# A change to a kernel

A Trainium2 kernel in Tile. Each change is traced through the code before it is run; then its result is given, and at the end why.

## The inputs

From the reference program:

~~~python
kernel_name = 'mk_hybrid_d1_jaxref_r4_fc7ed8'
~~~

The reference program's inputs, by name, type and shape:

~~~text
L0_attn_a_query: float32 [2, 1024, 512]
L0_attn_a_Wq: float32 [512, 512]
L0_attn_a_Wk: float32 [512, 512]
L0_attn_a_Wv: float32 [512, 512]
L0_attn_a_Wout: float32 [512, 512]
L0_attn_a_lambda_q1: float32 [16]
L0_attn_a_lambda_k1: float32 [16]
L0_attn_a_lambda_q2: float32 [16]
L0_attn_a_lambda_k2: float32 [16]
L0_attn_a_rms_weight: float32 [32]
L0_attn_b_ln_w: float32 [512]
L0_attn_b_ln_b: float32 [512]
L0_attn_b_W_in: float32 [512, 1536]
L0_attn_b_b_in: float32 [1536]
L0_attn_b_W_out: float32 [512, 512]
L0_attn_b_b_out: float32 [512]
L0_ffn_router_w: float32 [8, 512]
L0_ffn_down_w: float32 [8, 16, 512]
L0_ffn_up_w: float32 [8, 512, 16]
~~~

## The kernel

This version passes the check below. Parts that the changes do not touch are left out, as marked.

~~~python
import math
from contextlib import ExitStack
import numpy as np
import concourse.bass as bass
import concourse.tile as tile
from concourse import mybir
from concourse.masks import make_identity
from concourse._compat import with_exitstack
F32 = mybir.dt.float32
AF = mybir.ActivationFunctionType
ALU = mybir.AluOpType
AX = mybir.AxisListType
PSUM = bass.MemoryType.PSUM
P = 128
NB, T, E = 2, 1024, 512
NT = NB * T
JT = T // P
NTILE = NT // P
EC = E // P
NH, HD = 16, 16
NQ = 4
NE, NI = 8, 16
LAMBDA_INIT = 0.8 - 0.6 * math.exp(-0.3 * 12)
EPS = 1e-5
NEG = -1e30
def constants():
    f = np.float32
    t = np.arange(T, dtype=f)
    def tiled(a):
        return np.ascontiguousarray(a.reshape(JT, P, -1).transpose(1, 0, 2).reshape(P, -1))
    inv = (f(1.0) / np.power(f(10000.0), np.arange(0, HD, 2, dtype=f) / f(HD))).astype(f)
    fr = np.outer(t, inv).astype(f)
    rope_a = np.concatenate([tiled(np.cos(fr)), tiled(np.sin(fr)), tiled(-np.sin(fr))], axis=1).astype(f)
    rot = E // 2
    inv = (f(1.0) / np.power(f(10000.0), np.arange(0, rot, 2, dtype=f) / f(rot))).astype(f)
    fr = (t[:, None] * inv[None, :]).astype(f)
    rope_b = np.concatenate([tiled(np.cos(fr)), tiled(np.sin(fr))], axis=1).astype(f)
    x = np.linspace(0.0, 1.0, T // 2 + 1)
    taps = np.fft.irfft(np.exp(-0.5 * (x / 0.15) ** 2), n=T)
    lag = (128 * np.arange(JT)[None, :, None] + np.arange(P)[None, None, :] - np.arange(P)[:, None, None]) % T
    filt_k = taps[lag].reshape(P, JT * P).astype(f)
    tri = np.tile(np.tril(np.ones((NE, NE), f), -1).reshape(1, -1), (P, 1))
    return {"c_rope_a": rope_a, "c_rope_b": rope_b, "c_filt": filt_k, "c_tri": tri}
@with_exitstack
def hybrid_layer_kernel(ctx: ExitStack, tc: tile.TileContext, i: dict, out: bass.AP):
# ... lines 46 to 48 left out
    const = ctx.enter_context(tc.tile_pool(name="const", bufs=1))
    stat = ctx.enter_context(tc.tile_pool(name="stat", bufs=4))
    x_dram = i["query"].rearrange("b (j p) e -> p (b j) e", p=P)
    out_v = out.rearrange("b (j p) e -> p (b j) e", p=P)
    ident = const.tile([P, P], F32, tag="ident", name="ident")
    make_identity(nc, ident)
    def rsqrt(v, n, key):
        r0 = stat.tile([P, n], F32, tag=f"r0_{n}", name=f"r0_{key}")
        nc.scalar.activation(r0, v, AF.Ln)
        nc.scalar.activation(r0, r0, AF.Exp, scale=-0.5)
        t = stat.tile([P, n], F32, tag=f"rt_{n}", name=f"rt_{key}")
        nc.vector.scalar_tensor_tensor(t, v, -0.5, r0, ALU.mult, ALU.mult)
        nc.vector.tensor_mul(t, t, r0)
        r = stat.tile([P, n], F32, tag=f"rr_{n}", name=f"rr_{key}")
        nc.vector.scalar_tensor_tensor(r, t, 1.5, r0, ALU.add, ALU.mult)
        return r
    def norm_stats(srcs, key):
        n = len(srcs)
        mv = stat.tile([P, n, 2], F32, tag=f"mv_{n}", name=f"mv_{key}")
        for k, s in enumerate(srcs):
            st = stat.tile([P, 6], F32, tag="bnst", name=f"bn_{key}_{k}")
            nc.vector.bn_stats(st, s)
            nc.vector.bn_aggr(mv[:, k, :], st)
        v = stat.tile([P, n], F32, tag=f"var_{n}", name=f"var_{key}")
        nc.vector.tensor_scalar_add(v, mv[:, :, 1], EPS)
        return mv, rsqrt(v, n, key)
    def normalize(dst, src, mv, rstd, k):
        nc.vector.tensor_scalar(
            dst, src, mv[:, k, 0:1], rstd[:, k : k + 1], ALU.subtract, ALU.mult
        )
    PLACE = [4, 5, 6, 7, 3, 2, 1, 0]
    late = ctx.enter_context(ExitStack())
    with ExitStack() as sa:
        keep = sa.enter_context(tc.tile_pool(name="keep", bufs=1))
        a_sb = [keep.tile([P, JT, E], F32, tag=f"a{b}", name=f"a_{b}") for b in range(NB)]
        wrms = keep.tile([P, 1], F32, tag="wrms", name="wrms")
        neg_lam = keep.tile([P, 1], F32, tag="neg_lam", name="neg_lam")
        with ExitStack() as sp:
            early = ExitStack()
            wa = early.enter_context(tc.tile_pool(name="wa", bufs=1, side="right"))
            proj = early.enter_context(tc.tile_pool(name="proj", bufs=2, side="right"))
            big = sp.enter_context(tc.tile_pool(name="big", bufs=1))
            tally = sp.enter_context(tc.tile_pool(name="tally", bufs=2))
            work = sp.enter_context(tc.tile_pool(name="work", bufs=2))
            ps_s = sp.enter_context(tc.tile_pool(name="ps_s", bufs=3, space=PSUM))
            ps_m = sp.enter_context(tc.tile_pool(name="ps_m", bufs=2, space=PSUM))
            def misc(name):
                return ps_m.tile([P, 512], F32, tag="misc", name=name)
            def spare(name):
                return ps_s.tile([P, 2, 512], F32, tag="s", name=name)[:, 0, :]
            xin = {}
            def load_x(n):
                xin[n] = proj.tile([P, E], F32, tag="xin", name=f"xin_{n}", bufs=4)
                nc.sync.dma_start(xin[n], x_dram[:, n, :])
            for n in range(4):
                load_x(n)
            rope_a = wa.tile([P, 3, JT, HD // 2], F32, tag="rope_a", name="rope_a_sb")
            nc.sync.dma_start(rope_a, i["c_rope_a"].rearrange("p (s j f) -> p s j f", s=3, j=JT))
            wqkv = wa.tile([P, EC, NQ, 384], F32, tag="wqkv", name="wqkv")
            for qt in range(NQ):
                for w, name in enumerate(("Wq", "Wk", "Wv")):
                    nc.sync.dma_start(
                        wqkv[:, :, qt, w * P : (w + 1) * P],
                        i[name][:, qt * P : (qt + 1) * P].rearrange("(c p) f -> p c f", p=P),
                    )
                if qt == 0:
                    for n in range(4, JT):
                        load_x(n)
            for k in range(4):
                nc.sync.dma_start(wrms[32 * k : 32 * k + 32, :], i["rms_weight"].rearrange("(p o) -> p o", o=1))
            lam_in = wa.tile([P, 4, HD], F32, tag="lam_in", name="lam_in")
            for k, name in enumerate(("lambda_q1", "lambda_q2", "lambda_k1", "lambda_k2")):
                nc.sync.dma_start(lam_in[:, k, :], i[name].partition_broadcast(P))
            wdr = const.tile([P, EC, P + NE], F32, tag="wdr", name="wdr_sb")
            nc.sync.dma_start(wdr, i["w_dr"].rearrange("(c p) f -> p c f", p=P))
            wup = const.tile([P, E], F32, tag="wup", name="wup_sb")
            nc.sync.dma_start(wup, i["w_up"])
            tri = const.tile([P, NE, NE], F32, tag="tri", name="tri_sb")
            nc.sync.dma_start(tri, i["c_tri"].rearrange("p (e f) -> p e f", e=NE))
            mask = big.tile([P, T], F32, tag="mask", name="mask")
            nc.gpsimd.memset(mask, 0.0)
            nc.gpsimd.affine_select(
                out=mask[:, T - P : T],
                in_=mask[:, T - P : T],
# ... lines 133 to 139 left out
            for k in range(2):
                qp = wa.tile([P, 16, 32], F32, tag=f"qkpad{k}", name=f"qkpad{k}")
                nc.gpsimd.memset(qp, 0.0)
                qkpads.append(qp)
            vals = [big.tile([P, JT, P], F32, tag=f"v{k}", name=f"v{k}") for k in range(3)]
            lp = wa.tile([P, 2, HD], F32, tag="lp", name="lp")
            nc.vector.tensor_mul(lp, lam_in[:, 0:2, :], lam_in[:, 2:4, :])
            ls = wa.tile([P, 2], F32, tag="ls", name="ls")
# ... lines 148 to 154 left out
            def norm(b, g):
                xs = [xin[b * JT + 2 * g + k] for k in range(2)]
                mv, rstd = norm_stats(xs, f"a{b}_{g}")
                for k in range(2):
                    normalize(xs[k], xs[k], mv, rstd, k)
            def spread(b, j, bank):
                if j == 0:
                    xnT[b] = wa.tile([P, EC, T], F32, tag="xnT", name=f"xnT_{b}")
                xt = xin[b * JT + j]
                tp = bank(f"xnTp_{b}_{j}")
                for c in range(EC):
                    nc.tensor.transpose(tp[:, c * P : (c + 1) * P], xt[:, c * P : (c + 1) * P], ident)
                nc.scalar.copy(xnT[b][:, :, j * P : (j + 1) * P], tp.rearrange("p (c q) -> p c q", c=EC))
            qkT = {}
            COS, SIN, NSIN = range(3)
            def project(b, qt, j, bank, lo=0, hi=384):
                pp = bank(f"qkv_{b}_{qt}_{j}_{lo}")
                for c in range(EC):
                    nc.tensor.matmul(
                        pp[:, lo:hi],
                        xnT[b][:, c, j * P : (j + 1) * P],
                        wqkv[:, c, qt, lo:hi],
                        start=(c == 0),
                        stop=(c == EC - 1),
                    )
                if hi == 384:
                    nc.scalar.copy(vals[(b * NQ + qt) % 3][:, j, :], pp[:, 256:384])
                if lo == 256:
                    return
                key = f"{b}_{qt}_{j}"
                raw = proj.tile([P, 16, HD // 2, 2], F32, tag="raw", name=f"raw_{key}")
                nc.scalar.copy(raw, pp[:, 0:256].rearrange("p (g f s) -> p g f s", g=16, s=2))
                cos = rope_a[:, COS, j, None, :, None].to_broadcast([P, 16, HD // 2, 2])
                sin = rope_a[:, SIN, j, None, :].to_broadcast([P, 16, HD // 2])
                nsin = rope_a[:, NSIN, j, None, :].to_broadcast([P, 16, HD // 2])
                rb = proj.tile([P, 16, HD // 2, 2], F32, tag="rb", name=f"rb_{key}")
                nc.gpsimd.tensor_mul(rb[:, :, :, 0], raw[:, :, :, 1], nsin)
                nc.gpsimd.tensor_mul(rb[:, :, :, 1], raw[:, :, :, 0], sin)
                nc.gpsimd.tensor_mul(raw, raw, cos)
                nc.gpsimd.tensor_add(
                    qkpads[j % 2][:, :, 0:HD],
                    raw.rearrange("p g f s -> p g (f s)"),
                    rb.rearrange("p g f s -> p g (f s)"),
                )
            def turn(b, qt, j, bank):
                if j == 0:
                    qkT[b, qt] = big.tile([P, 2, 2, T], F32, tag="qkT", name=f"qkT_{b}_{qt}", bufs=2)
                tp = bank(f"qkTp_{b}_{qt}_{j}")
                qp = qkpads[j % 2]
                for c in range(4):
                    nc.tensor.transpose(
                        tp[:, c * P : (c + 1) * P],
                        qp[:, 4 * c : 4 * c + 4, :].rearrange("p g f -> p (g f)"),
                        ident,
                    )
                nc.scalar.copy(
                    qkT[b, qt][:, :, :, j * P : (j + 1) * P], tp.rearrange("p (s k q) -> p s k q", s=2, k=2)
                )
            PHASES = []
            for h in range(2):
                for e in range(4):
                    PHASES.append([(h, 7 - e, 5 * h + e, 0)] + ([(h, e - 1, 5 * h + e, 1)] if e else []))
            PHASES.insert(4, [(0, 3, 4, 1), (1, 3, 9, 1)])
            NP = len(PHASES)
            units = [(b, qt, blk) for b in range(NB) for qt in range(NQ) for blk in range(2)]
            NU = len(units)
            least, sums = {}, {}
            weights, turned = {}, {}
            held = {}
            def scores(n, ph):
                b, qt, blk = units[n]
                t = qkT[b, qt]
                rows = PHASES[ph]
                if ph == 0:
                    least[n] = tally.tile([P, 10, 2, 2], F32, tag="least", name=f"least_{n}")
                    sums[n] = [
                        tally.tile([P, 10, 2], F32, tag=f"sums{mm}", name=f"sums{mm}_{n}")
                        for mm in range(2)
                    ]
                    nc.gpsimd.memset(sums[n][0], 1.0)
                key = f"{n}_{ph}"
                s = [ps_s.tile([P, T], F32, tag="s", name=f"s{mm}_{key}") for mm in range(2)]
                ps = [
                    work.tile([P, T], F32, tag=f"p{mm}", name=f"p{mm}_{key}", bufs=(4, 2)[mm])
                    for mm in range(2)
                ]
                pieces, spans, at = [], [], 0
                for h, j, e, side in rows:
                    w = P * (j + 1)
                    spans.append((at, w, e, side))
                    for s0 in range(0, w, 512):
                        pieces.append((h, j, at + s0, s0, min(512, w - s0)))
                    at += w
                assert at == T
                for h, j, c0, s0, w in pieces:
                    for mm in range(2):
                        r0 = 64 * h + 32 * mm
                        nc.tensor.matmul(
                            s[mm][:, c0 : c0 + w],
                            t[r0 : r0 + HD, 0, blk, j * P : (j + 1) * P],
                            t[r0 : r0 + HD, 1, blk, s0 : s0 + w],
                            start=True,
                            stop=True,
                        )
                held[n, ph] = s, ps, spans
            def exponentials(n, ph):
                s, ps, spans = held[n, ph]
                for mm in range(2):
                    for c0, w, e, side in spans:
                        low = least[n][:, e, side, mm : mm + 1]
                        sv = s[mm][:, c0 : c0 + w]
                        nc.vector.tensor_tensor_reduce(
                            sv, sv, mask[:, T - w : T], -(HD**-0.5), 3.0e38, ALU.add, ALU.min, low
                        )
                    for c0, w, e, side in spans:
                        low = least[n][:, e, side, mm : mm + 1]
                        sv = s[mm][:, c0 : c0 + w]
                        nc.scalar.activation(
                            ps[mm][:, c0 : c0 + w],
                            sv,
                            AF.Exp,
                            bias=low,
                            scale=-1.0,
                            accum_out=sums[n][mm][:, e, side : side + 1],
                        )
            def join(n, ph):
                _, ps, spans = held.pop((n, ph))
                key = f"{n}_{ph}"
                (e0, i0), (e1, i1) = spans[0][2:], spans[-1][2:]
                if len(spans) == 1:
                    pick = (slice(None), slice(e0, e0 + 1), i0)
                elif e0 == e1:
                    pick = (slice(None), e0, slice(0, 2))
                else:
                    pick = (slice(None), slice(e0, e1 + 1, e1 - e0), 1)
                ratio = tally.tile([P, 2], F32, tag="ratio", name=f"ratio_{key}", bufs=4)
                rv = ratio[:, 0 : len(spans)]
                nc.vector.reciprocal(rv, sums[n][1][pick])
                nc.vector.scalar_tensor_tensor(rv, sums[n][0][pick], neg_lam, rv, ALU.mult, ALU.mult)
                for k, (c0, w, e, side) in enumerate(spans):
                    nc.vector.scalar_tensor_tensor(
                        ps[0][:, c0 : c0 + w],
                        ps[1][:, c0 : c0 + w],
                        ratio[:, k : k + 1],
                        ps[0][:, c0 : c0 + w],
                        ALU.mult,
                        ALU.add,
                    )
                weights[n, ph] = ps[0]
            def transpose(n, ph, half):
                if half == 0:
                    dt = work.tile([P, JT, P], F32, tag="dt", name=f"dt_{n}_{ph}", bufs=7)
                    k = 0
                    for h, j, _, _ in PHASES[ph]:
                        for kk in range(j + 1):
                            turned[n, h, j, kk] = (dt, k)
                            k += 1
                    weights[n, ph] = (weights[n, ph], dt)
                d, dt = weights[n, ph]
                tp = misc(f"dtp_{n}_{ph}_{half}")
                for k in range(4):
                    c0 = 512 * half + k * P
                    nc.tensor.transpose(tp[:, k * P : (k + 1) * P], d[:, c0 : c0 + P], ident)
                nc.scalar.copy(dt[:, 4 * half : 4 * half + 4, :], tp.rearrange("p (k q) -> p k q", k=4))
            def weigh(n, h):
                b, qt, blk = units[n]
                po = misc(f"po_{n}_{h}")
                col = 32 * (2 * blk + h)
                order = [[(7 - g, k) for k in range(8 - g)] + [(g, k) for k in range(g + 1)] for g in range(4)]
                for step in range(JT + 1):
                    for g in range(4):
                        j, k = order[g][step]
                        dt, at = turned[n, h, j, k]
                        c0 = 0 if j >= 4 else P
                        nc.tensor.matmul(
                            po[32 * g : 32 * g + 32, c0 : c0 + P],
                            vals[(b * NQ + qt) % 3][:, k, col : col + 32],
                            dt[:, at, :],
                            start=(k == 0),
                            stop=(k == j),
                            tile_position=(0, 32 * g),
                        )
                oT = work.tile([P, 2 * P], F32, tag="oT", name=f"oT_{n}_{h}")
                nc.scalar.copy(oT, po[:, 0 : 2 * P])
                turned[n, h] = oT
            def finish(n, h):
                key = f"{n}_{h}"
                oT = turned[n, h]
                tp = misc(f"oTp_{key}")
                for k in range(2):
                    nc.tensor.transpose(tp[:, k * P : (k + 1) * P], oT[:, k * P : (k + 1) * P], ident)
                turned[n, h] = tp
            def place(n, h):
                b, qt, blk = units[n]
                key = f"{n}_{h}"
                tp = turned[n, h]
                rec = tally.tile([P, 5, 2], F32, tag="rec", name=f"rec_{key}")
                nc.vector.reciprocal(rec, sums[n][0][:, 5 * h : 5 * h + 5, :])
                col = 32 * (4 * qt + 2 * blk + h)
                for side in range(2):
                    nc.vector.tensor_mul(
                        a_sb[b][:, 4 * side : 4 * side + 4, col : col + 32],
                        tp[:, side * P : (side + 1) * P].rearrange("p (g f) -> p g f", g=4),
                        rec[:, side : side + 4, side, None].to_broadcast([P, 4, 32]),
                    )
            small, large = {}, {}
            def at(which, t, what, *args):
                which.setdefault(t, []).append((what, args))
            def do(which, t):
                for what, args in which.pop(t, ()):
                    what(*args)
            for n in range(NU):
                t = n * NP
                nxt = n // 2 + 1
                if nxt < NB * NQ:
                    b, qt = divmod(nxt, NQ)
                    for k, (t_in, t_turn, t_v) in enumerate(((0, 3, 3), (1, 4, 4), (4, 6, 6), (5, 8, 8))):
                        j = 4 * (n % 2) + k
                        if qt == 0:
                            if j % 2 == 0:
                                for q in range(2):
                                    at(large, t + t_in - 12 + q, load_x, b * JT + j + q)
                                at(large, t + t_in - 4, norm, b, j // 2)
                            at(small, t + t_in - 1, spread, b, j, misc)
                        at(large, t + t_in, project, b, qt, j, misc, 0, 256)
                        at(large, t + t_v, project, b, qt, j, misc, 256, 384)
                        at(small, t + t_turn, turn, b, qt, j, misc)
                for h, (t_sum, t_end) in enumerate(((7, 8), (NP + 2, NP + 3))):
                    at(large, t + t_sum, weigh, n, h)
                    at(small, t + t_end, finish, n, h)
                    at(large, t + t_end, place, n, h)
            ordered = {mybir.EngineType.PE, mybir.EngineType.DVE, mybir.EngineType.Activation}
            with tc.manual_schedule(engines=ordered):
                for j in range(JT):
                    if j % 2 == 0:
                        norm(0, j // 2)
                    spread(0, j, spare)
                for j in range(JT + 1):
                    if j < JT:
                        project(0, 0, j, spare)
                    if j >= 1:
                        turn(0, 0, j - 1, spare)
                for t in range(NU * NP + 4):
                    now, last, old = (divmod(t - k, NP) if 0 <= t - k < NU * NP else None for k in range(3))
                    if now:
                        scores(*now)
# ... lines 401 to 409 left out
                    if t == (NU - 2) * NP:
                        early.close()
                        xpool = late.enter_context(
                            tc.tile_pool(name="xpool", bufs=1, side="right", reuse_waits="tile")
                        )
                        x_sb = xpool.tile([P, NTILE, E], F32, tag="x", name="x_sb")
                        for g in range(4):
                            nc.sync.dma_start(x_sb[:, 4 * g : 4 * g + 4, :], x_dram[:, 4 * g : 4 * g + 4, :])
                        mixw = sa.enter_context(
                            tc.tile_pool(name="mixw", bufs=1, side="right", reuse_waits="tile")
                        )
                        filt = mixw.tile([P, JT, P], F32, tag="filt", name="filt_sb")
                        nc.sync.dma_start(filt, i["c_filt"].rearrange("p (d q) -> p d q", d=JT))
                        wout = mixw.tile([P, EC, E], F32, tag="wout", name="wout_sb")
                        nc.sync.dma_start(wout, i["Wout"].rearrange("(c p) f -> p c f", p=P))
                        for c in range(EC):
                            nc.gpsimd.tensor_scalar_mul(wout[:, c, :], wout[:, c, :], wrms)
                assert not small and not large
        with ExitStack() as sb:
            wb = sb.enter_context(tc.tile_pool(name="wb", bufs=1, reuse_waits="tile"))
            work = sb.enter_context(tc.tile_pool(name="workb", bufs=2, reuse_waits="tile"))
            ps_w = sb.enter_context(tc.tile_pool(name="ps_w", bufs=6, space=PSUM))
            ps_t = sb.enter_context(tc.tile_pool(name="ps_t", bufs=2, space=PSUM))
            def load_b(name, src, shape):
                t = wb.tile(shape, F32, tag=name, name=f"{name}_sb")
                nc.sync.dma_start(t, src)
                return t
            win = wb.tile([P, EC, 3 * E], F32, tag="win", name="win_sb")
            for c in range(EC):
                nc.sync.dma_start(win[:, c, :], i["W_in"][c * P : (c + 1) * P, :])
            lnw = load_b("lnw", i["ln_w"].rearrange("(c p) -> p c", p=P), [P, EC])
            lnb = load_b("lnb", i["ln_b"].rearrange("(c p) -> p c", p=P), [P, EC])
            rope_b = load_b(
                "rope_b", i["c_rope_b"].rearrange("p (s j f) -> p s j f", s=2, j=JT), [P, 2, JT, E // 4]
            )
            wob = load_b("wob", i["W_out"].rearrange("(c p) f -> p c f", p=P), [P, EC, E])
            bias = wb.tile([P, 3 * E], F32, tag="bias", name="bias_sb")
            nc.sync.dma_start(bias, i["b_in"].partition_broadcast(P))
            bout = wb.tile([P, E], F32, tag="bout", name="bout_sb")
            nc.sync.dma_start(bout, i["b_out"].partition_broadcast(P))
            one = wb.tile([P, 1], F32, tag="one", name="one")
            nc.gpsimd.memset(one, 1.0)
            def wide(name):
                return ps_w.tile([P, 512], F32, tag="wide", name=name)
            def w2k(name, tag, bufs=2):
                return work.tile([P, E], F32, tag=tag, name=name, bufs=bufs)
            def transposed(dst, src, key):
                tp = ps_t.tile([P, 512], F32, tag="tp", name=f"tp_{key}")
                for c in range(EC):
                    nc.tensor.transpose(tp[:, c * P : (c + 1) * P], src[:, c * P : (c + 1) * P], ident)
                nc.scalar.copy(dst, tp.rearrange("p (c q) -> p c q", c=EC))
            def moments(n, key):
                st = stat.tile([P, 6], F32, tag="bnst", name=f"bn_{key}")
                nc.vector.bn_stats(st, x_sb[:, n, :])
                mv = stat.tile([P, 2], F32, tag="mv", name=f"mv_{key}")
                nc.vector.bn_aggr(mv, st)
                return mv
            ys, yns, yTs = {}, {}, {}
            def filtered(n):
                b, j = divmod(n, JT)
                y = wide(f"y_{n}")
                for k in range(JT):
                    nc.tensor.matmul(
                        y, filt[:, (j - k) % JT, :], a_sb[b][:, PLACE[k], :], start=(k == 0), stop=(k == JT - 1)
                    )
                sq = w2k(f"sq_{n}", "sq", bufs=1)
                nc.scalar.activation(sq, y, AF.Square)
                ms = stat.tile([P, NH], F32, tag="ms", name=f"ms_{n}")
# ... lines 478 to 481 left out
                nc.vector.tensor_mul(
                    yns[n].rearrange("p (h f) -> p h f", h=NH),
                    y.rearrange("p (h f) -> p h f", h=NH),
                    r[:, :, None].to_broadcast([P, NH, 2 * HD]),
                )
            def mixed(n):
                yT = work.tile([P, EC, P], F32, tag="yT", name=f"yT_{n}", bufs=1)
                transposed(yT, yns[n], f"y{n}")
                yTs[n] = yT
            def projected(n):
                z = wide(f"z_{n}")
                for c in range(EC):
                    nc.tensor.matmul(z, yTs[n][:, c, :], wout[:, c, :], start=(c == 0), stop=(c == EC - 1))
                nc.vector.tensor_add(x_sb[:, n, :], x_sb[:, n, :], z)
            scales, xns, xTs, hidden, acts = {}, {}, {}, {}, {}
            def expert_norm(ns, which):
                key = f"f{which}_{ns[0]}"
                g = len(ns)
                mv = stat.tile([P, g, 2], F32, tag=f"mv_{g}", name=f"mv_{key}")
                for k, n in enumerate(ns):
                    st = stat.tile([P, 6], F32, tag="bnst", name=f"bn_{key}_{k}")
                    nc.vector.bn_stats(st, x_sb[:, n, :])
                    nc.vector.bn_aggr(mv[:, k, :], st)
                v = stat.tile([P, g], F32, tag=f"var_{g}", name=f"var_{key}")
                nc.vector.tensor_scalar_add(v, mv[:, :, 1], EPS)
                r = rsqrt(v, g, key)
                if g == 1:
                    xns[n] = w2k(f"xn_{key}", "xn")
                    nc.vector.tensor_scalar(xns[n], x_sb[:, n, :], mv[:, 0, 0:1], r, ALU.subtract, ALU.mult)
                    return
                shift = stat.tile([P, g], F32, tag=f"shift_{g}", name=f"shift_{key}")
                nc.vector.scalar_tensor_tensor(shift, mv[:, :, 0], -1.0, r, ALU.mult, ALU.mult)
                for k, n in enumerate(ns):
                    scales[n] = r[:, k : k + 1], shift[:, k : k + 1]
            def expert_turn(ns, which):
                for n in ns:
                    if n in scales:
                        r, shift = scales.pop(n)
                        xns[n] = w2k(f"xn_g{n}", "xn")
                        nc.scalar.activation(xns[n], x_sb[:, n, :], AF.Identity, bias=shift, scale=r)
                    key = f"f{which}_{n}"
                    xTs[n] = work.tile([P, EC, P], F32, tag="fxT", name=f"xT_{key}", bufs=4)
                    transposed(xTs[n], xns.pop(n), key)
            def expert_hidden(ns, which):
                key = f"f{which}_{ns[0]}"
                hidden[key] = banks = []
                for k0 in range(0, len(ns), 2):
                    part = ns[k0 : k0 + 2]
                    hr = wide(f"hr_{key}_{k0}")[:, 0 : len(part) * (P + NE)]
                    hr = hr.rearrange("p (k f) -> p k f", k=len(part))
                    for k, n in enumerate(part):
                        xT = xTs.pop(n)
                        for c in range(EC):
                            nc.tensor.matmul(
                                hr[:, k, :], xT[:, c, :], wdr[:, c, :], start=(c == 0), stop=(c == EC - 1)
                            )
                    banks.append((slice(k0, k0 + len(part)), hr[:, :, 0:P], hr[:, :, P : P + NE]))
            def expert_gate(ns, which):
                key = f"f{which}_{ns[0]}"
                g = len(ns)
                banks = hidden.pop(key)
                sg = work.tile([P, 4, P], F32, tag="sg", name=f"sg_{key}")[:, 0:g, :]
                mx = stat.tile([P, g], F32, tag=f"mx_{g}", name=f"mx_{key}")
                w = stat.tile([P, g, NE], F32, tag=f"gw_{g}", name=f"gw_{key}")
                for ks, h, logits in banks:
                    nc.vector.tensor_scalar_max(sg[:, ks, :], h, -88.0)
                    nc.vector.tensor_reduce(mx[:, ks], logits, AX.X, ALU.max)
                    nc.vector.tensor_sub(
                        w[:, ks, :], logits, mx[:, ks, None].to_broadcast([P, ks.stop - ks.start, NE])
                    )
                nc.scalar.activation(w, w, AF.Exp)
                nc.scalar.activation(sg, sg, AF.Exp, scale=-1.0)
                nc.scalar.activation(sg, sg, AF.Ln, bias=one)
                nc.scalar.activation(sg, sg, AF.Exp, scale=-1.0)
                sm = stat.tile([P, g], F32, tag=f"sm_{g}", name=f"sm_{key}")
                nc.vector.tensor_reduce(sm, w, AX.X, ALU.add)
                nc.vector.reciprocal(sm, sm)
                nc.vector.tensor_mul(w, w, sm[:, :, None].to_broadcast([P, g, NE]))
                other = w[:, :, None, :].to_broadcast([P, g, NE, NE])
                own = w[:, :, :, None].to_broadcast([P, g, NE, NE])
                both = work.tile([P, 2, 4, NE, NE], F32, tag="xn", name=f"ranks_{key}")
                gt, eq = both[:, 0, 0:g], both[:, 1, 0:g]
                nc.vector.tensor_tensor(gt, other, own, ALU.is_gt)
                nc.vector.tensor_tensor(eq, other, own, ALU.is_equal)
                nc.vector.tensor_mul(eq, eq, tri[:, None, :, :].to_broadcast([P, g, NE, NE]))
                nc.vector.tensor_add(gt, gt, eq)
                rank = stat.tile([P, g, NE], F32, tag=f"rank_{g}", name=f"rank_{key}")
                nc.vector.tensor_reduce(rank, gt, AX.X, ALU.add)
                gate = stat.tile([P, g, NE], F32, tag=f"gate_{g}", name=f"gate_{key}")
# ... lines 571 to 573 left out
                sgv = sg.rearrange("p k (e f) -> p k e f", e=NE)
                nc.vector.tensor_mul(sgv, sgv, gate[:, :, :, None].to_broadcast([P, g, NE, NI]))
                acts[key] = sg
            def expert_back(ns, which):
                key = f"f{which}_{ns[0]}"
                g = len(ns)
                sg = acts.pop(key)
                tp = ps_t.tile([P, 4, P], F32, tag="tp", name=f"atp_{key}")[:, 0:g, :]
                for k in range(g):
                    nc.tensor.transpose(tp[:, k, :], sg[:, k, :], ident)
                aT = work.tile([P, 4, P], F32, tag="aT", name=f"aT_{key}", bufs=1)[:, 0:g, :]
                nc.scalar.copy(aT, tp)
                acts[key] = aT
            def expert_up(ns, which):
                key = f"f{which}_{ns[0]}"
                aT = acts.pop(key)
                for k, n in enumerate(ns):
                    po = wide(f"po_{key}_{k}")
                    nc.tensor.matmul(po, aT[:, k, :], wup, start=True, stop=True)
                    nc.vector.tensor_add(x_sb[:, n, :], x_sb[:, n, :], po)
                    if which == 1:
                        nc.sync.dma_start(out_v[:, n, :], x_sb[:, n, :])
            def prepare():
                lnb_w = work.tile([P, EC, P], F32, tag="hT", name="lnb_w", bufs=1)
                nc.vector.tensor_copy(lnb_w, lnb[:, :, None].to_broadcast([P, EC, P]))
                for s in range(3):
                    pb = wide(f"pbias_{s}")
                    for c in range(EC):
                        nc.tensor.matmul(
                            pb, lnb_w[:, c, :], win[:, c, s * E : (s + 1) * E], start=(c == 0), stop=(c == EC - 1)
                        )
                    nc.vector.tensor_add(bias[:, s * E : (s + 1) * E], bias[:, s * E : (s + 1) * E], pb)
                for c in range(EC):
                    nc.gpsimd.tensor_scalar_mul(win[:, c, :], win[:, c, :], lnw[:, c : c + 1])
            hns, hTs, qkvs, QTs, acc, wss = {}, {}, {}, {}, {}, {}
            def attn_norm(n):
                key = f"b{n}"
                mv = moments(n, key)
                v = stat.tile([P, 2], F32, tag="var_b", name=f"var_{key}")
# ... lines 613 to 622 left out
            def attn_turn(n):
                hTs[n] = work.tile([P, EC, P], F32, tag="hT", name=f"hT_b{n}", bufs=1)
                transposed(hTs[n], hns.pop(n), f"b{n}")
            def rope(t, j, key):
                left = t[:, 0 : E // 2].rearrange("p (f s) -> p f s", s=2)
                cos = rope_b[:, 0, j, :, None].to_broadcast([P, E // 4, 2])
                sin = rope_b[:, 1, j, :]
                ra = work.tile([P, E // 4, 2], F32, tag="ra", name=f"ra_{key}")
                rb = work.tile([P, E // 4, 2], F32, tag="rb", name=f"rb_{key}")
                nc.vector.tensor_mul(ra, left, cos)
                nc.vector.scalar_tensor_tensor(rb[:, :, 0], left[:, :, 1], -1.0, sin, ALU.mult, ALU.mult)
                nc.gpsimd.tensor_mul(rb[:, :, 1], left[:, :, 0], sin)
                nc.gpsimd.tensor_add(left, ra, rb)
            def attn_qkv(n, s):
                b, j = divmod(n, JT)
                key = f"{'qkv'[s]}{n}"
                if s == 2:
                    n2 = stat.tile([P, 1], F32, tag="n2", name=f"n2_{n}")
# ... lines 641 to 652 left out
                if s == 2:
                    nc.gpsimd.tensor_mul(t, t, qkvs[n, 1])
                    if j == 0:
                        acc[b] = work.tile([P, E], F32, tag="acc", name=f"acc_{b}", bufs=1)
# ... lines 657 to 659 left out
            def attn_q(n):
                QTs[n] = work.tile([P, EC, P], F32, tag="QT", name=f"QT_{n}", bufs=9)
                transposed(QTs[n], qkvs[n, 0], f"q{n}")
            def attn_sum(b):
                pc = wide(f"pc_{b}")
                for c in range(EC):
                    nc.tensor.matmul(pc[:, c : c + 1], acc[b][:, c * P : (c + 1) * P], one, start=True, stop=True)
                col = stat.tile([P, EC], F32, tag="acol", name=f"acol_{b}")
                nc.vector.tensor_copy(col, pc[:, 0:EC])
                wss[b] = work.tile([P, EC, E], F32, tag="ws", name=f"ws_{b}", bufs=1)
                for c in range(EC):
                    nc.vector.tensor_scalar_mul(wss[b][:, c, :], wob[:, c, :], col[:, c : c + 1])
            def attn_out(n):
                py = wide(f"py_{n}")
                for c in range(EC):
                    nc.tensor.matmul(py, QTs[n][:, c, :], wss[n // JT][:, c, :], start=(c == 0), stop=(c == EC - 1))
                nc.vector.tensor_add(x_sb[:, n, :], x_sb[:, n, :], py)
# ... lines 677 to 680 left out
                    def due(what, lag, *args, listed=False):
                        n = t - lag
                        if 0 <= n < NTILE:
                            what([n] if listed else n, *args)
# ... lines 685 to 755 left out
def kernel(**inputs):
# ... lines 757 to 771 left out
    args = {
        k[3:]: nc.dram_tensor(k, a.shape, mybir.dt.from_np(a.dtype), kind="ExternalInput").ap()
        for k, a in arrays.items()
    }
    out = nc.dram_tensor("out_dram", (NB, T, E), F32, kind="ExternalOutput").ap()
# ... lines 777 to 781 left out
~~~

## The check

Each version is built for the chip and then run in the instruction-level simulator with its race detector on. The run must end, and the outputs must be finite and agree with the reference within bounds. A version can fail by a data race, a semaphore race, a deadlock, NaN or inf, wrong values, a read of memory that it has not written, or a refusal by the build. The simulator fills memory that was never written with NaN and refuses most reads of bytes that still belong to an earlier tile. Tile gives a tile its slot at its first write; tiles of one tag take their slots in the order in which the code first writes them, while other ready work may be reordered; a deadlock over slots is found when the kernel is built.

## Change 1, to the kernel above

~~~diff
--- before.py
+++ after.py
@@ -76,7 +76,7 @@
         nc.vector.tensor_scalar(
             dst, src, mv[:, k, 0:1], rstd[:, k : k + 1], ALU.subtract, ALU.mult
         )
-    PLACE = [4, 5, 6, 7, 3, 2, 1, 0]
+    PLACE = [2, 7, 6, 5, 4, 3, 1, 0]
     late = ctx.enter_context(ExitStack())
     with ExitStack() as sa:
         keep = sa.enter_context(tc.tile_pool(name="keep", bufs=1))
@@ -210,11 +210,13 @@
                 nc.scalar.copy(
                     qkT[b, qt][:, :, :, j * P : (j + 1) * P], tp.rearrange("p (s k q) -> p s k q", s=2, k=2)
                 )
+            def entry(h, j):
+                return 2 * PLACE[j] + h
             PHASES = []
-            for h in range(2):
-                for e in range(4):
-                    PHASES.append([(h, 7 - e, 5 * h + e, 0)] + ([(h, e - 1, 5 * h + e, 1)] if e else []))
-            PHASES.insert(4, [(0, 3, 4, 1), (1, 3, 9, 1)])
+            for e in range(4):
+                for h in range(2):
+                    PHASES.append([(h, 7 - e)] + ([(1 - h, e - 1)] if e else []))
+            PHASES.append([(0, 3), (1, 3)])
             NP = len(PHASES)
             units = [(b, qt, blk) for b in range(NB) for qt in range(NQ) for blk in range(2)]
             NU = len(units)
@@ -226,12 +228,10 @@
                 t = qkT[b, qt]
                 rows = PHASES[ph]
                 if ph == 0:
-                    least[n] = tally.tile([P, 10, 2, 2], F32, tag="least", name=f"least_{n}")
+                    least[n] = tally.tile([P, 16, 2], F32, tag="least", name=f"least_{n}")
                     sums[n] = [
-                        tally.tile([P, 10, 2], F32, tag=f"sums{mm}", name=f"sums{mm}_{n}")
-                        for mm in range(2)
+                        tally.tile([P, 16], F32, tag=f"sums{mm}", name=f"sums{mm}_{n}") for mm in range(2)
                     ]
-                    nc.gpsimd.memset(sums[n][0], 1.0)
                 key = f"{n}_{ph}"
                 s = [ps_s.tile([P, T], F32, tag="s", name=f"s{mm}_{key}") for mm in range(2)]
                 ps = [
@@ -239,14 +239,14 @@
                     for mm in range(2)
                 ]
                 pieces, spans, at = [], [], 0
-                for h, j, e, side in rows:
+                for h, j in rows:
                     w = P * (j + 1)
-                    spans.append((at, w, e, side))
+                    spans.append((at, w, entry(h, j)))
                     for s0 in range(0, w, 512):
-                        pieces.append((h, j, at + s0, s0, min(512, w - s0)))
+                        pieces.append((s0, h, j, at + s0, min(512, w - s0)))
                     at += w
                 assert at == T
-                for h, j, c0, s0, w in pieces:
+                for s0, h, j, c0, w in sorted(pieces):
                     for mm in range(2):
                         r0 = 64 * h + 32 * mm
                         nc.tensor.matmul(
@@ -260,14 +260,14 @@
             def exponentials(n, ph):
                 s, ps, spans = held[n, ph]
                 for mm in range(2):
-                    for c0, w, e, side in spans:
-                        low = least[n][:, e, side, mm : mm + 1]
+                    for c0, w, e in spans:
+                        low = least[n][:, e, mm : mm + 1]
                         sv = s[mm][:, c0 : c0 + w]
                         nc.vector.tensor_tensor_reduce(
                             sv, sv, mask[:, T - w : T], -(HD**-0.5), 3.0e38, ALU.add, ALU.min, low
                         )
-                    for c0, w, e, side in spans:
-                        low = least[n][:, e, side, mm : mm + 1]
+                    for c0, w, e in spans:
+                        low = least[n][:, e, mm : mm + 1]
                         sv = s[mm][:, c0 : c0 + w]
                         nc.scalar.activation(
                             ps[mm][:, c0 : c0 + w],
@@ -275,23 +275,19 @@
                             AF.Exp,
                             bias=low,
                             scale=-1.0,
-                            accum_out=sums[n][mm][:, e, side : side + 1],
+                            accum_out=sums[n][mm][:, e : e + 1],
                         )
             def join(n, ph):
                 _, ps, spans = held.pop((n, ph))
                 key = f"{n}_{ph}"
-                (e0, i0), (e1, i1) = spans[0][2:], spans[-1][2:]
-                if len(spans) == 1:
-                    pick = (slice(None), slice(e0, e0 + 1), i0)
-                elif e0 == e1:
-                    pick = (slice(None), e0, slice(0, 2))
-                else:
-                    pick = (slice(None), slice(e0, e1 + 1, e1 - e0), 1)
+                entries = [e for _, _, e in spans]
+                step = entries[-1] - entries[0] or 1
+                pick = (slice(None), slice(entries[0], entries[-1] + 1, step))
                 ratio = tally.tile([P, 2], F32, tag="ratio", name=f"ratio_{key}", bufs=4)
                 rv = ratio[:, 0 : len(spans)]
                 nc.vector.reciprocal(rv, sums[n][1][pick])
                 nc.vector.scalar_tensor_tensor(rv, sums[n][0][pick], neg_lam, rv, ALU.mult, ALU.mult)
-                for k, (c0, w, e, side) in enumerate(spans):
+                for k, (c0, w, _) in enumerate(spans):
                     nc.vector.scalar_tensor_tensor(
                         ps[0][:, c0 : c0 + w],
                         ps[1][:, c0 : c0 + w],
@@ -305,7 +301,7 @@
                 if half == 0:
                     dt = work.tile([P, JT, P], F32, tag="dt", name=f"dt_{n}_{ph}", bufs=7)
                     k = 0
-                    for h, j, _, _ in PHASES[ph]:
+                    for h, j in PHASES[ph]:
                         for kk in range(j + 1):
                             turned[n, h, j, kk] = (dt, k)
                             k += 1
@@ -316,16 +312,28 @@
                     c0 = 512 * half + k * P
                     nc.tensor.transpose(tp[:, k * P : (k + 1) * P], d[:, c0 : c0 + P], ident)
                 nc.scalar.copy(dt[:, 4 * half : 4 * half + 4, :], tp.rearrange("p (k q) -> p k q", k=4))
-            def weigh(n, h):
+            PARTS = [
+                (0, 3, [[(0, 7, 0)], [(1, 7, 0)], [(0, 6, 0), (0, 0, P)], [(1, 6, 0), (1, 0, P)]]),
+                (
+                    3,
+                    8,
+                    [
+                        [(0, 5, 0), (0, 3, P)],
+                        [(1, 5, 0), (1, 3, P)],
+                        [(0, 4, 0), (0, 2, P), (0, 1, 2 * P)],
+                        [(1, 4, 0), (1, 2, P), (1, 1, 2 * P)],
+                    ],
+                ),
+            ]
+            def weigh(n, part):
                 b, qt, blk = units[n]
-                po = misc(f"po_{n}_{h}")
-                col = 32 * (2 * blk + h)
-                order = [[(7 - g, k) for k in range(8 - g)] + [(g, k) for k in range(g + 1)] for g in range(4)]
-                for step in range(JT + 1):
-                    for g in range(4):
-                        j, k = order[g][step]
+                _, _, groups = PARTS[part]
+                po = misc(f"po_{n}_{part}")
+                order = [[(h, j, c0, k) for h, j, c0 in g for k in range(j + 1)] for g in groups]
+                for blocks in zip(*order):
+                    for g, (h, j, c0, k) in enumerate(blocks):
                         dt, at = turned[n, h, j, k]
-                        c0 = 0 if j >= 4 else P
+                        col = 32 * (2 * blk + h)
                         nc.tensor.matmul(
                             po[32 * g : 32 * g + 32, c0 : c0 + P],
                             vals[(b * NQ + qt) % 3][:, k, col : col + 32],
@@ -334,29 +342,31 @@
                             stop=(k == j),
                             tile_position=(0, 32 * g),
                         )
-                oT = work.tile([P, 2 * P], F32, tag="oT", name=f"oT_{n}_{h}")
-                nc.scalar.copy(oT, po[:, 0 : 2 * P])
-                turned[n, h] = oT
-            def finish(n, h):
-                key = f"{n}_{h}"
-                oT = turned[n, h]
-                tp = misc(f"oTp_{key}")
-                for k in range(2):
-                    nc.tensor.transpose(tp[:, k * P : (k + 1) * P], oT[:, k * P : (k + 1) * P], ident)
-                turned[n, h] = tp
-            def place(n, h):
+                full = P * (part + 1)
+                oT = work.tile([P, 3 * P], F32, tag="oT", name=f"oT_{n}_{part}")
+                nc.scalar.copy(oT[:, 0:full], po[:, 0:full])
+                nc.scalar.copy(oT[64:P, full : full + P], po[64:P, full : full + P])
+                turned[n, part] = oT
+            def finish(n, part):
+                oT = turned[n, part]
+                tp = misc(f"oTp_{n}_{part}")
+                full = P * (part + 1)
+                for c0 in range(0, full, P):
+                    nc.tensor.transpose(tp[:, c0 : c0 + P], oT[:, c0 : c0 + P], ident)
+                nc.tensor.transpose(tp[:, full : full + 64], oT[64:P, full : full + P], ident[64:P, 64:P])
+                turned[n, part] = tp
+            def place(n, part):
                 b, qt, blk = units[n]
-                key = f"{n}_{h}"
-                tp = turned[n, h]
-                rec = tally.tile([P, 5, 2], F32, tag="rec", name=f"rec_{key}")
-                nc.vector.reciprocal(rec, sums[n][0][:, 5 * h : 5 * h + 5, :])
-                col = 32 * (4 * qt + 2 * blk + h)
-                for side in range(2):
-                    nc.vector.tensor_mul(
-                        a_sb[b][:, 4 * side : 4 * side + 4, col : col + 32],
-                        tp[:, side * P : (side + 1) * P].rearrange("p (g f) -> p g f", g=4),
-                        rec[:, side : side + 4, side, None].to_broadcast([P, 4, 32]),
-                    )
+                tp = turned[n, part]
+                lo, hi, _ = PARTS[part]
+                rec = tally.tile([P, 5, 2], F32, tag="rec", name=f"rec_{n}_{part}")[:, 0 : hi - lo, :]
+                nc.vector.reciprocal(rec, sums[n][0][:, 2 * lo : 2 * hi].rearrange("p (r h) -> p r h", h=2))
+                col = 32 * (4 * qt + 2 * blk)
+                nc.vector.tensor_mul(
+                    a_sb[b][:, lo:hi, col : col + 64].rearrange("p r (h f) -> p r h f", h=2),
+                    tp[:, 0 : 64 * (hi - lo)].rearrange("p (r h f) -> p r h f", h=2, f=32),
+                    rec[:, :, :, None].to_broadcast([P, hi - lo, 2, 32]),
+                )
             small, large = {}, {}
             def at(which, t, what, *args):
                 which.setdefault(t, []).append((what, args))
~~~

### Trace

1. Hunks in order.
- `PLACE` becomes `[2, 7, 6, 5, 4, 3, 1, 0]`. It is read by the new `entry` and by `filtered`.
- `entry(h, j) = 2*PLACE[j] + h`. `PHASES` pairs head h with head `1 - h`.
- `least` becomes `[P, 16, 2]`, `sums` becomes `[P, 16]`, and the memset of `sums[n][0]` is removed.
- `pieces` are sorted by `s0` before the matmuls into the `s` tiles of `ps_s`.
- `exponentials` and `join` index by `entry`.
- `weigh`, `finish` and `place` work by `part`: `po` and `tp` (tag `misc`), `oT` grown to `[P, 3*P]`, columns of `a_sb`.

2. Phases by hand, with entries.
- ph0 (0,7): 0. ph1 (1,7): 1.
- ph2 (0,6),(1,0): 2, 5. ph3 (1,6),(0,0): 3, 4.
- ph4 (0,5),(1,1): 6, 15. ph5 (1,5),(0,1): 7, 14.
- ph6 (0,4),(1,2): 8, 13. ph7 (1,4),(0,2): 9, 12.
- ph8 (0,3),(1,3): 10, 11.

`NP` stays 9 and each phase totals 1024 columns. Entries 0 to 15 are each written once by `accum_out`. In `join` the steps are 1, 1, 3, 1, 9, 7, 5, 3, 1, all positive, and `slice(6, 16, 9)` gives 6 and 15 in span order.

3. Does a read of `sums` need the removed memset? The schedule line is unchanged: `((7, 8), (NP + 2, NP + 3))`. `place` part 0 at t+8 reads entries 0:6, written in ph0 to ph3. Part 1 at t+12 reads 6:16, written in ph4 to ph8. The memset covered slots that the old layout read and never wrote, and the new layout has no such slot. The wait of the first accumulator write on the memset goes with it. `least` is written by `tensor_tensor_reduce` before the `activation` reads the same entry.

4. `weigh` bookkeeping. Part 0 group lengths are 8, 8, 7+1, 7+1. Part 1 lengths are 6+4, 6+4, 5+3+2, 5+3+2. `zip` drops nothing. Within one quadrant of `po` each group ends before the next `start`, so a cleared bit loses no open sum. In part 0, quadrants 0 and 1 write columns 0:128, and quadrants 2 and 3 write 0:256. The copies read `po[:, 0:128]` and `po[64:P, 128:256]`, both written. Part 1 reads 0:256 on all partitions and 256:384 on partitions 64 up, also written. These matmuls share row position 0 and differ only in column tile, which the Trainium skill's page "PSUM — Partial Sum Buffer" allows in one bank.

5. Layout into `a_sb`. For part 0 the columns of `tp` are (0,7),(1,7),(0,6),(1,6), then (0,0),(1,0) at 256−128 = columns 128:192, so rows 0, 1, 2 hold j = 7, 6, 0. This matches `PLACE[7]=0`, `PLACE[6]=1`, `PLACE[0]=2`. For part 1, rows 3 to 7 hold j = 5, 4, 3, 2, 1, matching `PLACE[5..1] = 3..7`. The widths 192 and 320 equal the columns written. `rec` is ordered (row, head), as the entries are.

6. Slots. `dt` has 7 slots. The lines that time `transpose` are left out. `weigh` part 0 at t+7 frees ph0 to ph3. Part 1 at t+11 holds ph4 to ph8, five tiles, where the old head 1 also held ph4 to ph8. The old ph4 tile served both heads and now serves part 1 alone, so no tile lives longer. `oT` grows by 512 bytes in each of 2 slots, 1024 bytes per partition. `least` and `sums` shrink. The total cannot be formed from the printed lines.

7. Score matmuls and banks. `s[mm]` is `[P, 1024]` fp32, two banks, with columns 0:512 in the first and 512:1024 in the second. The operands start at partition `r0 = 64*h + 32*mm` with 16 rows, so the four (h, mm) pairs are four row tiles.

Before the change each phase used one head, so each `s[mm]` saw one row tile. The exception was `(0,3),(1,3)`, where head 0 wrote 0:512 and head 1 wrote 512:1024, in different banks.

After the change ph2 has pieces, as (s0, h, j, c0, w): (0,0,6,0,512), (0,1,0,896,128), (512,0,6,512,384). In that sorted order TensorE issues:
- `s[0][0:512]` at row 0, then `s[1][0:512]` at row 32;
- `s[0][896:1024]` at row 64, then `s[1][896:1024]` at row 96;
- `s[0][512:896]` at row 0, then `s[1][512:896]` at row 32.

The second bank of `s[0]` is written from row tile 64 and, two instructions later, from row tile 0, on all 128 partitions. The second bank of `s[1]` is written from row tiles 96 and 32.

8. Does anything order those two writes? The columns are disjoint, so there is no data dependency between them, and no printed line adds a wait. `manual_schedule` fixes the issue order on TensorE. The Trainium skill's page "TensorE: Matmul & The Clock Gate" says matmuls start and end in program order, but that matmuls on different row groups run concurrently, starting a few nanoseconds apart. The matmul between the pair is on a third row tile and separates nothing. The PSUM page says different row tiles cannot access one bank at the same time, that software must synchronise them, and that such writes raise the collision error even at few columns. Tile gives two TensorE instructions queue order only, which does not cover writes from different row tiles into one bank. The suspicion stands.

9. Middle and last phases. In ph4 head 1 writes 768:1024 and head 0 writes 512:768, one bank. In ph6 head 1 writes 640:1024 and head 0 writes 512:640. In ph3, ph5 and ph7 the sort puts head 0's short piece first, then head 1's piece at 0:512, then head 1's piece in the second bank. Two 512-column matmuls lie between that pair, the first on row tile 64, which spaces the writes but adds no semaphore. Phases 0, 1 and 8 keep one row tile per bank.

10. `finish`. The last transpose reads `oT[64:P, ...]` and `ident[64:P, 64:P]`, both starting at partition 64, a legal row position with 64 rows. It writes `tp[:, full : full + 64]`, in the same bank as the 128-row transposes just before it. A 128-row tile spans the rows of the 64-row tile. The Trainium skill does not say whether that pair can overlap, so this is a possible second conflict, and it comes later, at t+8.

11. Weighing. Indices, written regions, slots and `PLACE` agree, and every operand is legal for its engine, so nothing points to a refusal, NaN or wrong placement. The first fault met is in `scores(0, 2)`: row tiles 64 and 0 write the second bank of `s[0]` with no wait between them. It recurs in every unit on any schedule. The transpose in `finish` ranks below it. The forecast is a PSUM bank conflict reported as a data race.

Verdict before the run: it fails with a data race (chance of passing: 22 in 100).

### Result

The version failed with a data race.

~~~text
PsumBankConflict: PSUM bank conflict (core 0): PE WRITE(s0_0_2_495) and the earlier PE WRITE(s0_0_2_495) both use PSUM bank 5, partitions 0-31, and nothing orders them: the earlier instruction is PE instruction #115 and engine PE is only synchronized with PE instructions through #107. PSUM collision: two Tensor Engine matmuls from different row tiles (stationary operands at SBUF partitions 64 and 0, tiling mode 32x128) write the same PSUM bank quadrant (partitions 0-127 and 0-127) without ordering. The PE array runs different row tiles of one tiling mode concurrently; on trn2 this is NRT error 1004 (PSUM_COLLISION) at 4 or more fp32 columns per matmul and silently wrong sums at 1-2 columns.
Prior Instruction I-501 :  PE Matmult out=[dt.float32@s0_0_2_495_set+896:[[1024, 128], [1, 128]]] in=[dt.float32@qkT_0_0_313_set+264192:[[4096, 16], [1, 128]], dt.float32@qkT_0_0_313_set+262144:[[4096, 16], [1, 128]]] start_tensor_calc=True stop_tensor_calc=True tile_size=(32, 128) tile_position=(64, 0) 
Current Instruction I-503 :  PE Matmult out=[dt.float32@s0_0_2_495_set+512:[[1024, 128], [1, 384]]] in=[dt.float32@qkT_0_0_313_set+2560:[[4096, 16], [1, 384]], dt.float32@qkT_0_0_313_set+768:[[4096, 16], [1, 128]]] start_tensor_calc=True stop_tensor_calc=True tile_size=(32, 128) tile_position=(0, 0)  update:S[PE_49]+=5
~~~

## Trying a fix

Steps 7 and 8 found it: `s0_0_2_495` takes I-501 at +896 from row tile 64 and I-503 at +512 from row tile 0, both in bank 5. `(1 - h, e - 1)` set this off in phases 2 to 7; pairing each head with itself cures all.

~~~diff
--- before.py
+++ after.py
@@ -216,5 +216,5 @@
             for e in range(4):
                 for h in range(2):
-                    PHASES.append([(h, 7 - e)] + ([(1 - h, e - 1)] if e else []))
+                    PHASES.append([(h, 7 - e)] + ([(h, e - 1)] if e else []))
             PHASES.append([(0, 3), (1, 3)])
             NP = len(PHASES)
~~~

Each `s[mm]` bank now sees one row tile; phase 8 keeps its heads in separate banks. The paired entries become 2,4; 3,5; 6,14; 7,15; 8,12; 9,13; 10,11, so `join` still slices in span order, and the phases each part needs stay the same. No slot or space total changes. The main risk is the 64-row transpose in `finish`, which shares a bank with 128-row ones, but its tiling mode differs from theirs. Chance of passing: 84 in 100.

The patched version passed the check.

The run confirms that keeping each bank of the score tiles on one head cures the fault (phase 8 still holds both heads, in separate banks); the patched version was not run on a chip. It adds no wait. It gives up the pairing of head h with head `1 - h`, and so any overlap of the two heads' score matmuls inside phases 2 to 7. A semaphore wait in `scores`, before the `s0 = 512` piece, could have kept that pairing. The `finish` transpose was run as well and raised nothing.

## Why change 1 failed

The rule stands in the Trainium skill's page "PSUM — Partial Sum Buffer": different row tiles may not access one bank at the same time, and software must synchronise them. It is the chip's own rule: at 4 or more fp32 columns per matmul the page gives error 1004. Before the change every phase but `(0, 3),(1, 3)` held one head, and that phase split its heads at column 512, the bank boundary.

The trace in hindsight. Steps 7 and 8 decided it and named the reported pair. Step 8's "raise the collision error even at few columns" is false at 1-2 columns, where the page gives silently wrong sums and no error. Whether 7 slots of `dt` suffice rested on left-out lines. The patched version keeps the `finish` transposes of step 10 unchanged, so the checker accepts them. Its pass also clears the slot and space doubts of step 6.

To carry over. When a change puts matmuls whose operands start at different partitions into one PSUM tile, list the bank, the quadrants written and the row tile of every matmul piece. Where one bank and quadrant would be written from two row tiles of one tiling mode, either give each row tile its own bank or make sure that a semaphore wait or an explicit drain orders those writes, since TensorE issue order does not separate them.
